# A change to a kernel

A Trainium2 kernel in raw Bass. Each change is traced through the code before it is run; then its result is given, and at the end why.

## The inputs

From the reference program:

~~~python
kernel_name = 'mk_gnn_resnorm_d1_gnn_r32_bc97b8'
_drawn_inputs = setup_inputs
def setup_inputs(seed: int=0):
    np.random.seed(seed)
    _w = jnp.asarray
    def _rec_inputs():
        import jax
        import jax.numpy as jnp
        _gk = jax.random.key(seed)
        x = -0.000202 + 1 * jax.random.normal(jax.random.fold_in(_gk, 1), (3125, 128), jnp.float32)
        _s = jax.random.randint(jax.random.fold_in(_gk, 2), (50000,), 0, 3125, jnp.int32)
        _d = jax.random.randint(jax.random.fold_in(_gk, 3), (50000,), 0, 3125, jnp.int32)
        _loop = jnp.arange(3125, dtype=jnp.int32)
        src = jnp.concatenate([_s, _d, _loop])
        dst = jnp.concatenate([_d, _s, _loop])
        _o = jnp.argsort(dst, stable=True)
        src = src[_o]
        dst = dst[_o]
        edge_attr_16 = -1.40915e-05 + 1.00011 * jax.random.normal(jax.random.fold_in(_gk, 12), (103125, 16), jnp.float32)
        return (x, src, dst, edge_attr_16)
    x, src, dst, edge_attr_16 = _rec_inputs()
    def _L0_gnn_setup():
        import jax, jax.numpy as jnp
        import numpy as np
        N_NODES = 50000
        N_EDGES = 20000
        HIDDEN = 128
        EDGE_FEATS = 16
        NUM_LAYERS = 4
        NUM_GRAPHS = 64
        LN_EPS = 1e-05
        key = jax.random.key(seed)
        ks = jax.random.split(key, 12)
        s = 1.0 / np.sqrt(HIDDEN)
        se = 1.0 / np.sqrt(EDGE_FEATS)
        return {'x': jax.random.normal(ks[0], (N_NODES, HIDDEN), jnp.float32), 'batch_index': jnp.sort(jax.random.randint(ks[1], (N_NODES,), 0, NUM_GRAPHS)), 'edge_index': jax.random.randint(ks[2], (2, N_EDGES), 0, N_NODES), 'edge_attr': jax.random.normal(ks[3], (N_EDGES, EDGE_FEATS), jnp.float32), 'We': jax.random.uniform(ks[4], (EDGE_FEATS, HIDDEN), jnp.float32, -se, se), 'be': jax.random.uniform(ks[5], (HIDDEN,), jnp.float32, -se, se), 'W1': jax.random.uniform(ks[6], (NUM_LAYERS, HIDDEN, HIDDEN), jnp.float32, -s, s), 'b1': jax.random.uniform(ks[7], (NUM_LAYERS, HIDDEN), jnp.float32, -s, s), 'W2': jax.random.uniform(ks[8], (NUM_LAYERS, HIDDEN, HIDDEN), jnp.float32, -s, s), 'b2': jax.random.uniform(ks[9], (NUM_LAYERS, HIDDEN), jnp.float32, -s, s), 'ln_g': jnp.ones((NUM_LAYERS, HIDDEN), jnp.float32), 'ln_b': jnp.zeros((NUM_LAYERS, HIDDEN), jnp.float32)}
    _L0_gnn_all = _L0_gnn_setup()
    _L0_gnn_in = {k: v for k, v in _L0_gnn_all.items() if k in ('We', 'be', 'W1', 'b1', 'W2', 'b2', 'ln_g', 'ln_b')}
    del _L0_gnn_all
    return {'x': x, 'src': src, 'dst': dst, 'edge_attr_16': edge_attr_16, 'L0_gnn_We': _L0_gnn_in['We'], 'L0_gnn_be': _L0_gnn_in['be'], 'L0_gnn_W1': _L0_gnn_in['W1'], 'L0_gnn_b1': _L0_gnn_in['b1'], 'L0_gnn_W2': _L0_gnn_in['W2'], 'L0_gnn_b2': _L0_gnn_in['b2'], 'L0_gnn_ln_g': _L0_gnn_in['ln_g'], 'L0_gnn_ln_b': _L0_gnn_in['ln_b']}
def setup_inputs(seed=0):
    import zlib
    import numpy as np
    out = dict(_drawn_inputs(seed))
    spreads = {'L0_gnn_ln_g': (1.0, 0.2), 'L0_gnn_ln_b': (0.0, 0.1)}
    factors = {'L0_gnn_b1': 8.0, 'L0_gnn_b2': 8.0}
    for name, (base, spread) in spreads.items():
        noise = np.random.default_rng([zlib.crc32(name.encode()), seed]).standard_normal(out[name].shape)
        drawn = base * np.exp(spread * noise) if base else spread * noise
        out[name] = jnp.asarray(drawn.astype(out[name].dtype))
    for name, factor in factors.items():
        out[name] = (out[name] * factor).astype(out[name].dtype)
    return out
~~~

## The kernel

This version passes the check below. Parts that the changes do not touch are left out, as marked.

~~~python
import concourse.bass as bass
from concourse import mybir
from contextlib import ExitStack
F32 = mybir.dt.float32
BF16 = mybir.dt.bfloat16
FP8 = mybir.dt.float8e4
U8 = mybir.dt.uint8
I32 = mybir.dt.int32
ALU = mybir.AluOpType
ACT = mybir.ActivationFunctionType
AX = mybir.AxisListType
NODES, HID = 3125, 128
# ... lines 13 to 15 left out
P = 128
NB = 125
BLOCKS = NODES // NB
BPG = 5
GROUPS = BLOCKS // BPG
GN = NB * BPG
GF = BPG * HID
GA, GB = 3 * NB, 2 * NB
EPP = 29
CE = P * EPP
CHUNKS = -(-EDGES // CE)
TAIL0 = EDGES - CE
OVERLAP = (CHUNKS - 1) * CE - TAIL0
DIRECT = 6
SORTED = EPP - DIRECT
SPARE = 1
FILLED = BLOCKS + SPARE
FETCHED = SPARE + DIRECT
TILES = FILLED + DIRECT
SLOTS = P * TILES
SORT_SLOTS = P * FILLED
ROWS = SORT_SLOTS + P * SORTED
REC = 20
TB = 4
BATCHES = -(-TILES // TB)
ACT_BATCHES = BLOCKS // TB
RING = 4
AHEAD = 2
WIN = 128
ZW = NODES + WIN
WINDOWS = -(-NODES // WIN)
PAIRS = CHUNKS // 2
# ... lines 48 to 54 stand in the diff
    def at(self, base):
        self.base, self.n = base, 0
    def __call__(self, ins):
        self.n += 1
        ins.then_inc(self.sem, 1)
        self.eng.wait_ge(self.sem, self.base + self.n)
def gnn_kernel(nc, x, src, dst, attr, we, be, w1, b1, w2, b2, ln_g, ln_b, out):
    ctx = ExitStack()
    with ctx:
        def sb(name, shape, dt=F32):
            return ctx.enter_context(nc.sbuf_tensor(name, shape, dt))
        def sem(name):
            return ctx.enter_context(nc.semaphore(name))
        table = nc.dram_tensor("table", (NODES, HID), F32, kind="Internal").ap()
        records = nc.dram_tensor("records", (CHUNKS * ROWS, REC), F32, kind="Internal").ap()
# ... lines 70 to 74 left out
        before = sb("before", [P, P], BF16)
        before_f = sb("before_f", [P, P])
        iota_i = sb("iota_i", [P, P], I32)
        iota_f = sb("iota_f", [P, P])
# ... lines 79 to 81 left out
        iota1 = sb("iota1", [P, WIN])
# ... lines 83 to 87 left out
        we_stack = sb("we_stack", [STACK, HID], BF16)
# ... lines 89 to 99 left out
        EC = CHUNKS * EPP
        src_i = sb("src_i", [P, EC], I32)
        dst_i = sb("dst_i", [P, EC], I32)
        block_f = sb("block_f", [P, EC])
# ... lines 104 to 112 left out
        first_i = sb("first_i", [1, CHUNKS], I32)
        first_all = sb("first_all", [P, CHUNKS])
        own = sb("own", [P, SORTED, BLOCKS], BF16)
        run = [sb(f"run{n}", [P, 16 + SORTED, BLOCKS], BF16) for n in range(2)]
        rank_w = sb("rank_w", [P, SORTED, BLOCKS])
        rank1 = sb("rank1", [P, SORTED])
        over = sb("over", [P, SORTED])
        orun = [sb(f"orun{n}", [P, 16 + SORTED]) for n in range(2)]
        otot = sb("otot", [P, 1], BF16)
        rr = sb("rr", [P, SORTED])
# ... lines 123 to 130 left out
        row_i = [sb(f"row_i{n}", [P, SORTED], I32) for n in range(2)]
        rec = [sb(f"rec{n}", [P, EPP, REC]) for n in range(2)]
# ... lines 133 to 136 left out
        targets = sb("targets", [P, CHUNKS * TILES + TB])
        spare_src = sb("spare_src", [P, (CHUNKS + 1) * FETCHED], I32)
        stack_now = [sb(f"stack_now{n}", [STACK, SLOTS], BF16) for n in range(2)]
        pick_now = [sb(f"pick_now{n}", [NB, BLOCKS * P], FP8) for n in range(2)]
        spare_now = [sb(f"spare_now{n}", [P, FETCHED], I32) for n in range(2)]
        gath = [sb(f"gath{n}", [P, FETCHED * HID]) for n in range(2)]
        msg = [sb(f"msg{n}", [P, TB * HID]) for n in range(RING)]
        hot = [sb(f"hot{n}", [P, TB, WIN]) for n in range(RING)]
# ... lines 145 to 147 left out
        parts = sb("parts", [NB, 3, GROUPS * GF], BF16)
# ... lines 149 to 158 left out
        g_attr = rec[0][:, :, :].rearrange("p t w -> p (t w)")[:, 0:EPP * FEATS]
        g_src = sb("g_src", [P, 1], I32)
        g_dst = sb("g_dst", [P, 1])
        g_feat = sb("g_feat", [P, FEATS])
        g_cols = sb("g_cols", [FEATS, P])
        g_rows = gath[0][:, 0:HID]
        g_msg = msg[0][:, 0:HID]
        g_hot = hot[0][:, 0, :]
        psum = ctx.enter_context(nc.psum_tensor("psum", [P, 8 * 512], F32))
# ... lines 168 to 173 stand in the diff
        s_x = sem("x_loaded")
        s_we = sem("we_loaded")
        s_par = sem("params_loaded")
        s_cleared = sem("records_cleared")
        s_prep = sem("prep_steps")
        s_prep_pe = sem("prep_products")
        s_masked = sem("overlap_masked")
        s_attr = [sem(f"attr_loaded{n}") for n in range(2)]
        s_rank = sem("rank_steps")
        s_tot = sem("totals_ready")
        s_pre = sem("totals_before")
        s_row = sem("rows_ready")
        s_scat = [sem(f"records_scattered{n}") for n in range(2)]
# ... lines 187 to 192 left out
        s_pick = sem("picks_ready")
        s_strp = sem("stack_transposed")
        s_stc = sem("stack_copied")
# ... lines 196 to 198 left out
        s_str = [sem(f"stream_loaded{n}") for n in range(2)]
        s_staged = [sem(f"spare_staged{n}") for n in range(2)]
        s_gath = [sem(f"rows_gathered{n}") for n in range(2)]
        s_sum = sem("sums_ready")
        s_act = sem("messages_ready")
        s_left = sem("spare_messages_ready")
        s_leftstep = sem("spare_sums_ready")
# ... lines 206 to 212 stand in the diff
        s_z2p = sem("update_summed")
        s_z2 = sem("update_taken")
        s_upd = sem("update_steps")
        s_var = sem("variance_ready")
        s_std = sem("deviation_ready")
        s_h = sem("h_ready")
        s_tab = sem("table_rows_ready")
        s_parts = sem("parts_ready")
# ... lines 221 to 223 left out
        s_htr = sem("h_transposed")
        s_zc = sem("sums_started")
# ... lines 226 to 249 left out
        def apart(eng):
            eng.sem_inc(s_apart, 1)
# ... lines 252 to 261 left out
        def _(sp):
            for rows, e in ((dst_i, dst), (src_i, src)):
                last = (CHUNKS - 1) * EPP
                sp.dma_start(rows[:, 0:last].rearrange("p (k t) -> p k t", t=EPP),
                             e[0:(CHUNKS - 1) * CE].rearrange("(k p t) -> p k t", p=P, t=EPP)).then_inc(s_ends, 16)
# ... lines 267 to 298 left out
            with sp.Fori(0, PAIRS - 2) as i:
                for s in range(2):
                    read_slots(i * 2 + s, s, i + 1)
                    sp.wait_ge(s_slot, (i * 2 + s + 1) * 32)
                    sp.dma_start(rec[s][:, :, 0:FEATS], attr_of(i * 2 + s + 2)).then_inc(s_attr[s], 16)
            for s in range(2):
                read_slots(CHUNKS - 4 + s, s, PAIRS - 1)
                sp.wait_ge(s_slot, (CHUNKS - 3 + s) * 32)
                sp.dma_start(rec[s][:, :, 0:FEATS], attr_of(CHUNKS - 2 + s)).then_inc(s_attr[s], 16)
# ... lines 308 to 312 left out
            with sp.Fori(0, LAYERS) as l:
# ... lines 314 to 320 left out
                with sp.If(l < LAYERS - 1):
                    with sp.Fori(0, PAIRS) as i:
                        for s in range(2):
                            k = i * 2 + s
                            sp.wait_ge(s_sum, ((l + 1) * CHUNKS + k - 1) * BATCHES)
                            sp.dma_start(stack_now[s][:, :], stacks[bass.ds(k, 1)].rearrange("o a b -> (o a) b")).then_inc(s_str[s], 16)
                            sp.dma_start(pick_now[s][:, :].bitcast(U8), picks[bass.ds(k, 1)].rearrange("o a b -> (o a) b")).then_inc(s_str[s], 16)
# ... lines 328 to 333 left out
        def _(pool):
            G = nc.gpsimd
            G.memset(zeros[:, :], 0.0).then_inc(s_zero, 1)
# ... lines 337 to 341 left out
            G.memset(ones[:, :], 1.0).then_inc(s_const, 1)
            pool.wait_ge(s_const, 1)
            G.affine_select(out=ident[:, :], in_=ident[:, :], compare_op=ALU.not_equal, fill=1.0,
                            base=0, pattern=[[-1, P]], channel_multiplier=1)
            G.affine_select(out=before_f[:, :], in_=ones[:, :], compare_op=ALU.is_gt, fill=0.0,
                            base=0, pattern=[[1, P]], channel_multiplier=-1).then_inc(s_const, 1)
            last = slice((CHUNKS - 1) * EPP, EC)
            def mask(ap, fill):
                return G.affine_select(out=ap, in_=ap, compare_op=ALU.is_ge, fill=fill,
                                       base=-OVERLAP, pattern=[[1, EPP]], channel_multiplier=EPP)
            pool.wait_ge(s_masked, 1)
            mask(meta[:, last, 1], 0.0)
            mask(dst_f[:, last], NOWHERE).then_inc(s_masked, 1)
# ... lines 355 to 367 stand in the diff
                for t in range(FETCHED):
# ... lines 369 to 383 stand in the diff
            with pool.Fori(0, LAYERS) as l:
                with pool.If(0 < flag):
                    with pool.Fori(0, EC) as n:
                        pool.wait_ge(s_gtile, l * EC + n + 1)
                        apart(pool)
                        G.indirect_dma_start(out=g_rows, out_offset=None, in_=table,
                                             in_offset=bass.IndirectOffsetOnAxis(ap=g_src[:, 0:1], axis=0)).then_inc(s_ggath, 16)
                n = (l + 1) * GROUPS
                for c in range(GROUPS + 2):
                    if c < GROUPS:
                        pool.wait_ge(s_h, n + c - GROUPS + 1)
                        G.tensor_tensor(out=tab_rows[:, c, :], in0=h_rows[:, c, :], in1=be_wide[:, :], op=ALU.add).then_inc(s_tab, 1)
                    if 1 <= c <= GROUPS:
                        cols = slice((c - 1) * GF, c * GF)
                        pool.wait_ge(s_parts, n + max(c - 2, 0))
                        pool.wait_ge(s_part1, n - GROUPS + c)
                        G.tensor_tensor(out=rest[c % 2][:, :], in0=tab_rows[:, c - 1, :], in1=parts[:, 0, cols], op=ALU.subtract).then_inc(s_rest, 1)
                    if c >= 2:
                        cols = slice((c - 2) * GF, (c - 1) * GF)
                        pool.wait_ge(s_part2, n - GROUPS + c - 1)
                        G.tensor_tensor(out=parts[:, 2, cols], in0=rest[(c - 1) % 2][:, :], in1=parts[:, 1, cols], op=ALU.subtract).then_inc(s_parts, 1)
# ... lines 405 to 410 left out
        def start_sums(act, c, count):
            act.wait_ge(s_htr, count)
            nc.scalar.copy(z_cols[:, c * GN:(c + 1) * GN].rearrange("p (b n) -> p b n", b=BPG),
                           blocks(p_tr[:, 0:GF])[:, :, 0:NB]).then_inc(s_zc, 1)
        @blk.scalar
        def _(act):
# ... lines 417 to 419 left out
            def relu_batches(c, last_step):
                for b in range(ACT_BATCHES):
                    act.wait_ge(s_sc, c * BATCHES + b + 1)
                    act.wait_ge(s_sum, c * BATCHES + b + 1)
                    S.activation(msg[b % RING][:, :], bank(b % RING), ACT.Relu).then_inc(s_act, 1)
                    if b == 1:
                        last_step()
            def save_chunk(k, s):
                for b in range(4):
                    act.wait_ge(s_strp, k * 4 + b + 1)
                    lo, hi = b * 8, min(b * 8 + 8, TILES)
                    S.copy(stack_now[s][:, lo * P:hi * P], bank(2 + b % 2).bitcast(BF16)[0:STACK, 0:(hi - lo) * P]).then_inc(s_stc, 1)
                act.wait_ge(s_stc, (k + 1) * 4)
                act.dma_start(stacks[bass.ds(k, 1)].rearrange("o a b -> (o a) b"), stack_now[s][:, :]).then_inc(s_saved, 16)
                act.wait_ge(s_pick, (k + 1) * 7)
                act.dma_start(picks[bass.ds(k, 1)].rearrange("o a b -> (o a) b"), pick_now[s][:, :].bitcast(U8)).then_inc(s_saved, 16)
# ... lines 436 to 488 left out
        def _(dve):
            V = nc.vector
            TT = V.tensor_tensor
# ... lines 492 to 497 left out
            dve.sem_inc(s_slotfree, 1)
            dve.sem_inc(s_savefree, 2)
            dve.sem_inc(s_left, 1)
            dve.sem_inc(s_added, 2)
            dve.sem_inc(s_gfree, 1)
            dve.sem_inc(s_gz, 1)
# ... lines 504 to 527 left out
            dve.sem_inc(s_masked, 1)
            prep(V.tensor_copy(tmp_a[:, :], src_i[:, :]))
            prep(V.tensor_scalar(tmp_i[:, :], tmp_a[:, :], 1.0 / NB, 0.5 / NB - 0.5, ALU.mult, ALU.add))
            prep(V.tensor_copy(block_f[:, :], tmp_i[:, :]))
            prep(V.scalar_tensor_tensor(out=tmp_a[:, :], in0=block_f[:, :], scalar=-float(NB), in1=tmp_a[:, :], op0=ALU.mult, op1=ALU.add))
            prep(V.tensor_scalar(tmp_b[:, :], tmp_a[:, :], 0.0, None, ALU.is_lt))
            prep(V.scalar_tensor_tensor(out=tmp_b[:, :], in0=tmp_a[:, :], scalar=float(NB), in1=tmp_b[:, :], op0=ALU.is_ge, op1=ALU.subtract))
            TT(out=block_f[:, :], in0=block_f[:, :], in1=tmp_b[:, :], op=ALU.add)
            prep(V.scalar_tensor_tensor(out=tmp_a[:, :], in0=tmp_b[:, :], scalar=-float(NB), in1=tmp_a[:, :], op0=ALU.mult, op1=ALU.add))
            dve.wait_ge(s_masked, 2)
            V.tensor_copy(meta[:, :, 2].bitcast(I32), src_i[:, :])
            V.tensor_scalar(meta[:, :, 0], tmp_a[:, :], 1.0, None, ALU.add).then_inc(s_masked, 1)
# ... lines 540 to 558 stand in the diff
                for n, d in enumerate((1, 2, 4, 8, 16)):
                    a, b = orun[n % 2], orun[1 - n % 2]
# ... lines 561 to 569 stand in the diff
                rank(TT(out=rr[:, :], in0=rr[:, :], in1=rank1[:, :], op=ALU.add))
                TT(out=most[:, :], in0=most[:, :], in1=rr[:, :], op=ALU.max)
                V.tensor_scalar(bad_f[:, :], rr[:, :], float(P + 1), None, ALU.is_ge)
                rank(V.scalar_tensor_tensor(out=row_f[:, :], in0=rr[:, :], scalar=float(FILLED), in1=tile_f[:, :], op0=ALU.mult, op1=ALU.add))
                V.scalar_tensor_tensor(out=bad_f[:, :], in0=rank1[:, :], scalar=1.0, in1=bad_f[:, :], op0=ALU.is_lt, op1=ALU.add)
                rank(V.tensor_scalar(up[:, :], row_f[:, :], -1.0, float(SORT_SLOTS + FILLED), ALU.mult, ALU.add))
                V.tensor_scalar(row_f[:, :], row_f[:, :], -float(FILLED), None, ALU.add)
                rank(TT(out=up[:, :], in0=up[:, :], in1=lost_f[:, :], op=ALU.add))
                rank(TT(out=up[:, :], in0=up[:, :], in1=bad_f[:, :], op=ALU.mult))
                rank(TT(out=row_f[:, :], in0=row_f[:, :], in1=up[:, :], op=ALU.add))
                V.tensor_copy(rec[s][:, :, FEATS:REC].bitcast(I32), meta[:, bass.ds(k * EPP, EPP), :].bitcast(I32))
                TT(out=row_i[s][:, :], in0=row_f[:, :], in1=base_f[:, edges], op=ALU.add).then_inc(s_row, 1)
                assert rank.n == RANK_STEPS, rank.n
            UNPACK_STEPS = 4
            unp = Chain(dve, s_unp)
            def unpack_chunk(k, s):
# ... lines 586 to 591 left out
                V.tensor_copy(local_b[:, :], slots[:, 0:BLOCKS, FEATS]).then_inc(s_local, 1)
# ... lines 593 to 599 left out
                dve.sem_inc(s_stackrows, 1)
                V.tensor_copy(targets[:, bass.ds(k * TILES, TILES)], slots[:, :, FEATS + 1])
                V.tensor_copy(spare_now[s][:, :], slots[:, BLOCKS:TILES, FEATS + 2].bitcast(I32)).then_inc(s_staged[s], 1)
                V.tensor_copy(spare_src[:, bass.ds(k * FETCHED, FETCHED)], slots[:, BLOCKS:TILES, FEATS + 2].bitcast(I32)).then_inc(s_slotfree, 1)
                for b in range(7):
                    lo, hi = b * 4 * P, min(b * 4 + 4, BLOCKS) * P
                    dve.wait_ge(s_bc, k * 7 + b + 1)
                    apart(dve)
                    V.tensor_scalar(pick_now[s][:, lo:hi], bank(4 + b % 2)[0:NB, 0:hi - lo], part1[0:NB, 0:1], None, ALU.is_equal,
                                    saturate=False).then_inc(s_pick, 1)
# ... lines 610 to 617 stand in the diff
            prep(V.tensor_copy(wr[:, 1, :], we_stack[:, :]))
            prep(TT(out=wr[:, 3, :], in0=wr[:, 0, :], in1=wr[:, 1, :], op=ALU.subtract))
            prep(V.tensor_copy(we_stack[:, :], wr[:, 3, :]))
            prep(V.tensor_copy(wr[:, 2, :], we_stack[:, :]))
            prep(TT(out=wr[:, 3, :], in0=wr[:, 3, :], in1=wr[:, 2, :], op=ALU.subtract))
            for part in range(3):
                V.memset(part_sel[:, part:part + 1], 0.0)
            prep(V.tensor_scalar(part_sel[:, 3:4], part_f[0:STACK, :], 0.0, None, ALU.mult))
# ... lines 626 to 635 left out
            prep(V.tensor_copy(be_wide[:, :].rearrange("p (b f) -> p b f", b=BPG), be_all[:, :].unsqueeze(1).to_broadcast((NB, BPG, HID))))
            for c in range(GROUPS):
                cols = slice(c * GF, (c + 1) * GF)
                V.tensor_copy(h_rows[:, c, :], x_rows[:, c, :])
                TT(out=tab_rows[:, c, :], in0=x_rows[:, c, :], in1=be_wide[:, :], op=ALU.add).then_inc(s_tab, 1)
                dve.wait_ge(s_tab, c + 1)
                prep(V.tensor_copy(parts[:, 0, cols], tab_rows[:, c, :]))
                prep(TT(out=zn[:, :], in0=tab_rows[:, c, :], in1=parts[:, 0, cols], op=ALU.subtract))
# ... lines 644 to 686 stand in the diff
            V.tensor_copy(spare_src[:, CHUNKS * FETCHED:], spare_src[:, 0:FETCHED])
            dve.wait_ge(s_prep_pe, 4)
            V.tensor_reduce(flag_f[:, 0:1], first_row[0:1, CHUNKS:2 * CHUNKS], axis=AX.X, op=ALU.max)
            prep(V.tensor_reduce(flag_f[:, 1:2], bank(0)[0:1, 0:P], axis=AX.X, op=ALU.max))
            prep(V.tensor_scalar(flag_f[:, 0:1], flag_f[:, 0:1], float(WIN), None, ALU.is_ge))
            prep(V.tensor_scalar(flag_f[:, 1:2], flag_f[:, 1:2], float(SPARE * P + 1), None, ALU.is_ge))
            TT(out=flag_i[:, :], in0=flag_f[:, 0:1], in1=flag_f[:, 1:2], op=ALU.add).then_inc(s_flag, 1)
# ... lines 694 to 697 left out
            def statistics(z, count):
                for b in range(BPG):
                    last = V.bn_stats(stats[:, b, :], z[:, b * HID:(b + 1) * HID])
                upd(last)
                apart(dve)
                for b in range(BPG):
                    last = V.bn_aggr(mv[:, b, :], stats[:, b, :])
                last.then_inc(s_var, 1)
                dve.wait_ge(s_std, count)
                upd(V.reciprocal(rstd[:, :], std[:, :]))
            with dve.Fori(0, LAYERS) as l:
                with dve.If(0 < flag):
# ... lines 710 to 714 left out
                    with dve.Fori(0, CHUNKS) as k:
                        dve.wait_ge(s_gattr, (l * CHUNKS + k + 1) * 16)
                        apart(dve)
                        with dve.Fori(0, EPP) as t:
                            n = l * EC + k * EPP + t
                            gen.at(n)
                            at = k * EPP + t
                            V.tensor_copy(g_feat[:, :], g_attr[:, bass.ds(t * FEATS, FEATS)])
                            V.tensor_copy(g_dst[:, :], dst_f[:, bass.ds(at, 1)])
                            V.tensor_copy(g_src[:, :], src_i[:, bass.ds(at, 1)]).then_inc(s_gtile, 1)
                            dve.wait_ge(s_gtr, n + 1)
                            V.tensor_copy(g_cols[:, :], bank(0)[0:FEATS, 0:P]).then_inc(s_gcols, 1)
# ... lines 727 to 730 left out
                            with dve.Fori(0, WINDOWS) as w:
                                m = n * WINDOWS + w
                                V.tensor_scalar(g_hot, iota_f[:, :], g_dst[:, 0:1], None, ALU.is_equal).then_inc(s_ghot, 1)
                                dve.wait_ge(s_gwin, m + 1)
                                V.tensor_scalar(g_dst[:, :], g_dst[:, :], -float(WIN), None, ALU.add)
                                TT(out=z_cols[:, bass.ds(w * WIN, WIN)], in0=z_cols[:, bass.ds(w * WIN, WIN)], in1=p_win[0][:, 0:WIN],
                                   op=ALU.add).then_inc(s_gadd, 1)
# ... lines 738 to 740 left out
                for c in range(GROUPS):
# ... lines 742 to 746 left out
                    for b in range(BPG):
                        row = slice(b * HID, (b + 1) * HID)
                        last = V.scalar_tensor_tensor(out=zn[:, row], in0=z[:, row], scalar=mv[:, b, 0:1],
                                                      in1=g_all[:, bass.ds(l * HID, HID)], op0=ALU.subtract, op1=ALU.mult)
                    upd(last)
                    dve.sem_inc(s_z2, 1)
                    for b in range(BPG):
                        row = slice(b * HID, (b + 1) * HID)
                        last = V.scalar_tensor_tensor(out=zn[:, row], in0=zn[:, row], scalar=rstd[:, b:b + 1],
                                                      in1=b_all[:, bass.ds(l * HID, HID)], op0=ALU.mult, op1=ALU.add)
                    upd(last)
                    V.scalar_tensor_tensor(out=h_rows[:, c, :], in0=zn[:, :], scalar=0.0, in1=h_rows[:, c, :],
                                           op0=ALU.max, op1=ALU.add).then_inc(s_h, 1)
                    assert upd.n == UPD_STEPS
                with dve.If(l < LAYERS - 1):
                    dve.wait_ge(s_zc, (l + 2) * GROUPS)
# ... lines 763 to 768 left out
            for c in range(GROUPS):
# ... lines 770 to 773 left out
                for b in range(BPG):
                    row = slice(b * HID, (b + 1) * HID)
                    last = V.tensor_scalar(x_rows[:, c, row], z2[:, row], mv[:, b, 0:1], rstd[:, b:b + 1], ALU.subtract, ALU.mult)
                last.then_inc(s_final, 1)
        @blk.tensor
        def _(pe):
            T = nc.tensor
            def transpose_h(rows):
                for b in range(BPG):
                    last = T.transpose(p_tr[:, b * HID:b * HID + NB], rows[:, b * HID:(b + 1) * HID], ident[0:NB, 0:NB])
                last.then_inc(s_htr, 1)
# ... lines 785 to 787 left out
            T.transpose(bank(0)[0:CHUNKS, P:2 * P], ends[:, 1, :], ident[:, :]).then_inc(s_prep_pe, 1)
            pe.wait_ge(s_prep, 5)
            T.transpose(bank(1)[0:1, 0:CHUNKS], span[:, 0:1], ident[0:CHUNKS, 0:CHUNKS])
            T.transpose(bank(1)[0:1, CHUNKS:2 * CHUNKS], span[:, 2:3], ident[0:CHUNKS, 0:CHUNKS]).then_inc(s_prep_pe, 1)
            pe.wait_ge(s_prep, 6)
            T.matmul(bank(0)[:, 0:CHUNKS], ones[0:1, :], first_row[0:1, 0:CHUNKS], start=True, stop=True).then_inc(s_prep_pe, 1)
            pe.wait_ge(s_x, 16 * (GROUPS + 1))
            for c in range(GROUPS):
                if c:
# ... lines 797 to 807 stand in the diff
                    if b >= 2:
                        pe.wait_ge(s_pick, k * 7 + b - 1)
                    for j in range(b * 4, min(b * 4 + 4, BLOCKS)):
                        last = T.matmul(bank(4 + b % 2)[:, (j % 4) * P:(j % 4 + 1) * P], local_b[:, j:j + 1].to_broadcast((P, P)),
                                        ident_b[:, :], start=True, stop=True)
                    last.then_inc(s_bc, 1)
                pe.wait_ge(s_stackrows, k + 1)
                for b in range(4):
                    if b >= 2:
                        pe.wait_ge(s_stc, k * 4 + b - 1)
                    for j in range(b * 8, min(b * 8 + 8, TILES)):
                        last = T.transpose(bank(2 + b % 2).bitcast(BF16)[0:STACK, (j % 8) * P:(j % 8 + 1) * P],
# ... lines 820 to 875 stand in the diff
            flag = pe.value_load(flag_i[0:1, 0:1])
            with pe.Fori(0, LAYERS) as l:
                with pe.If(0 < flag):
                    for c in range(GROUPS):
                        pe.wait_ge(s_gz, l * GROUPS + c + 1)
                        for b in range(BPG):
                            last = T.transpose(p_tr[:, b * HID:b * HID + NB], h_rows[:, c, b * HID:(b + 1) * HID], ident[0:NB, 0:NB])
                        last.then_inc(s_gtrh, 1)
                    with pe.Fori(0, EC) as t:
                        n = l * EC + t
                        pe.wait_ge(s_gtile, n + 1)
                        T.transpose(bank(0)[0:FEATS, 0:P], g_feat[:, :], ident[:, :]).then_inc(s_gtr, 1)
                        pe.wait_ge(s_gcols, n + 1)
                        T.matmul(bank(1)[:, 0:HID], g_cols[:, :], we_f[:, :], start=True, stop=True).then_inc(s_gterm, 1)
                        pe.wait_ge(s_gmsg, n + 1)
                        apart(pe)
                        with pe.Fori(0, WINDOWS) as w:
                            pe.wait_ge(s_ghot, n * WINDOWS + w + 1)
                            T.matmul(p_win[0][:, 0:WIN], g_msg, g_hot, start=True, stop=True).then_inc(s_gwin, 1)
# ... lines 895 to 904 left out
                for c in range(GROUPS):
# ... lines 906 to 909 left out
                    for b in range(BPG):
                        T.matmul(z[:, b * HID:(b + 1) * HID], hid[:, b * NB:(b + 1) * NB], w_now[:, HID:2 * HID], start=True, stop=False)
                        last = T.matmul(z[:, b * HID:(b + 1) * HID], ones[0:1, 0:NB], b2_row[0:1, bass.ds(l * HID, HID)],
                                        start=False, stop=True)
                    last.then_inc(s_z2p, 1)
                    if c + 1 < GROUPS:
                        hidden(c + 1)
                    if c:
                        pe.wait_ge(s_h, n + c)
                        pe.wait_ge(s_zc, n + GROUPS + c - 1)
                        transpose_h(h_rows[:, c - 1, :])
                pe.wait_ge(s_h, n + GROUPS)
# ... lines 922 to 933 stand in the diff
    import numpy as _np
    import concourse.bacc as _bacc
    from concourse import mybir as _mybir
    from concourse.bass_utils import run_bass_kernel_spmd as _run
    nc = _bacc.Bacc("TRN2", target_bir_lowering=False, num_devices=1)
    arrays, args = {}, []
    for name in _INS:
# ... lines 941 to 947 left out
~~~

## The check

Each version is built for the chip and then run in the instruction-level simulator with its race detector on. The run must end, and the outputs must be finite and agree with the reference within bounds. A version can fail by a data race, a semaphore race, a deadlock, NaN or inf, wrong values, a read of memory that it has not written, or a refusal by the build. The simulator fills memory that was never written with NaN and refuses most reads of bytes that still belong to an earlier tile.

## Change 1, to the kernel above

~~~diff
--- before.py
+++ after.py
@@ -48,7 +48,7 @@
 STACK = 6 * FEATS
 NO_BLOCK, NOWHERE = 31.0, -1.0e6
 assert CHUNKS == 2 * PAIRS and GROUPS * BPG == BLOCKS and BLOCKS == ACT_BATCHES * TB + 1
-assert SPARE == 1 and BATCHES == ACT_BATCHES + 2 and BATCHES % RING == 0
+assert SPARE == 1 and BATCHES == ACT_BATCHES + 2 == 8 and BATCHES % RING == 0
 class Chain:
     def __init__(self, eng, sem):
         self.eng, self.sem, self.base, self.n = eng, sem, 0, 0
@@ -168,6 +168,7 @@
         bank = lambda n, m=1: psum[:, n * 512:(n + m) * 512]
         p_hid, p_z2, p_tr = bank(0, 2), [bank(2, 2), bank(4, 2)], bank(6, 2)
         p_win = [bank(4), bank(5)]
+        p_before = [bank(6), bank(7)]
         s_const = sem("consts_made")
         s_zero = sem("zeros_made")
         s_ends = sem("ends_loaded")
@@ -206,7 +207,7 @@
         s_hot = sem("one_hot_ready")
         s_sc = sem("batch_scattered")
         s_added = sem("window_added")
-        s_start = sem("edge_stage_starts")
+        s_again = sem("first_targets_again")
         s_wnow = sem("weights_staged")
         s_hidp = sem("hidden_summed")
         s_hid = sem("hidden_ready")
@@ -355,13 +356,19 @@
             pool.wait_ge(s_masked, 3)
             mask(block_f[:, last], NO_BLOCK).then_inc(s_masked, 1)
             pool.wait_ge(s_cleared, 16)
-            def scatter_records(k, s, use):
+            def scatter_records(s, tiles):
+                for t in tiles:
+                    G.indirect_dma_start(out=records, out_offset=bass.IndirectOffsetOnAxis(ap=row_i[s][:, t:t + 1], axis=0),
+                                         in_=rec[s][:, t, :], in_offset=None).then_inc(s_scat[s], 16)
+            def records_there(k, s, use):
                 pool.wait_ge(s_attr[s], use * 16)
                 pool.wait_ge(s_row, k + 1)
                 apart(pool)
-                for t in range(SORTED):
-                    G.indirect_dma_start(out=records, out_offset=bass.IndirectOffsetOnAxis(ap=row_i[s][:, t:t + 1], axis=0),
-                                         in_=rec[s][:, t, :], in_offset=None).then_inc(s_scat[s], 16)
+            def scatter_and_gather(k, s, use, use_before):
+                records_there(k, s, use)
+                scatter_records(s, range(0, SORTED // 2))
+                gather_spare(1 - s, use_before)
+                scatter_records(s, range(SORTED // 2, SORTED))
             def gather_spare(s, use):
                 pool.wait_ge(s_staged[s], use)
                 apart(pool)
@@ -369,15 +376,13 @@
                     G.indirect_dma_start(out=gath[s][:, t * HID:(t + 1) * HID], out_offset=None, in_=table,
                                          in_offset=bass.IndirectOffsetOnAxis(ap=spare_now[s][:, t:t + 1], axis=0),
                                          ).then_inc(s_gath[s], 16)
-            scatter_records(0, 0, 1)
+            records_there(0, 0, 1)
+            scatter_records(0, range(SORTED))
             pool.wait_ge(s_table, 16 * GROUPS)
             with pool.Fori(0, PAIRS - 1) as i:
-                scatter_records(i * 2 + 1, 1, i + 1)
-                gather_spare(0, i + 1)
-                scatter_records(i * 2 + 2, 0, i + 2)
-                gather_spare(1, i + 1)
-            scatter_records(CHUNKS - 1, 1, PAIRS)
-            gather_spare(0, PAIRS)
+                scatter_and_gather(i * 2 + 1, 1, i + 1, i + 1)
+                scatter_and_gather(i * 2 + 2, 0, i + 2, i + 1)
+            scatter_and_gather(CHUNKS - 1, 1, PAIRS, PAIRS)
             gather_spare(1, PAIRS)
             pool.wait_ge(s_flag, 1)
             flag = pool.value_load(flag_i[0:1, 0:1])
@@ -540,19 +545,21 @@
             dve.wait_ge(s_masked, 4)
             RANK_STEPS = 24
             rank = Chain(dve, s_rank)
-            def rank_chunk(k, s):
+            def rank_own(k, s):
                 rank.at(k * RANK_STEPS)
-                edges = bass.ds(k * EPP, SORTED)
-                own_in = block_f[:, edges].unsqueeze(2).to_broadcast((P, SORTED, BLOCKS))
-                TT(out=own[:, :, :], in0=own_in, in1=iota_f[:, 0:BLOCKS].unsqueeze(1).to_broadcast((P, SORTED, BLOCKS)), op=ALU.is_equal)
-                rank(TT(out=run[0][:, 16:, :], in0=own_in, in1=iota_f[:, 0:BLOCKS].unsqueeze(1).to_broadcast((P, SORTED, BLOCKS)), op=ALU.is_equal))
-                for n, d in enumerate((1, 2, 4, 8, 16)):
-                    a, b = run[n % 2], run[1 - n % 2]
+                own_in = block_f[:, bass.ds(k * EPP, SORTED)].unsqueeze(2).to_broadcast((P, SORTED, BLOCKS))
+                block_no = iota_f[:, 0:BLOCKS].unsqueeze(1).to_broadcast((P, SORTED, BLOCKS))
+                TT(out=own[:, :, :], in0=own_in, in1=block_no, op=ALU.is_equal)
+                rank(TT(out=run[0][:, 16:, :], in0=own_in, in1=block_no, op=ALU.is_equal))
+            def rank_run(steps):
+                for n in steps:
+                    d, a, b = 1 << n, run[n % 2], run[1 - n % 2]
                     rank(TT(out=b[:, 16:, :], in0=a[:, 16:, :], in1=a[:, 16 - d:16 - d + SORTED, :], op=ALU.add))
-                dve.sem_inc(s_tot, 1)
+            def rank_blocks(k, s):
                 dve.wait_ge(s_pre, 2 * k + 1)
-                rank(TT(out=rank_w[:, :, :], in0=run[1][:, 16:, :], in1=bank(0)[:, 0:BLOCKS].unsqueeze(1).to_broadcast((P, SORTED, BLOCKS)), op=ALU.add))
+                rank(TT(out=rank_w[:, :, :], in0=run[1][:, 16:, :], in1=p_before[0][:, 0:BLOCKS].unsqueeze(1).to_broadcast((P, SORTED, BLOCKS)), op=ALU.add))
                 rank(TT(out=rank_w[:, :, :], in0=rank_w[:, :, :], in1=own[:, :, :], op=ALU.mult))
+            def rank_over(k, s):
                 rank(V.tensor_reduce(rank1[:, :], rank_w[:, :, :], axis=AX.X, op=ALU.add))
                 V.tensor_scalar(over[:, :], rank1[:, :], float(P + 1), None, ALU.is_ge)
                 rank(V.tensor_scalar(orun[0][:, 16:], rank1[:, :], float(P + 1), None, ALU.is_ge))
@@ -561,9 +568,11 @@
                     rank(TT(out=b[:, 16:], in0=a[:, 16:], in1=a[:, 16 - d:16 - d + SORTED], op=ALU.add))
                 rank(V.tensor_copy(otot[:, :], orun[1][:, 16 + SORTED - 1:16 + SORTED]))
                 dve.sem_inc(s_tot, 1)
+            def rank_rows(k, s):
+                edges = bass.ds(k * EPP, SORTED)
                 dve.wait_ge(s_pre, 2 * k + 2)
                 V.tensor_scalar(tile_f[:, :], block_f[:, edges], -1.0, float(BLOCKS), ALU.mult, ALU.add)
-                rank(V.scalar_tensor_tensor(out=rr[:, :], in0=orun[1][:, 16:], scalar=bank(1)[:, 0:1], in1=rank1[:, :], op0=ALU.add, op1=ALU.subtract))
+                rank(V.scalar_tensor_tensor(out=rr[:, :], in0=orun[1][:, 16:], scalar=p_before[1][:, 0:1], in1=rank1[:, :], op0=ALU.add, op1=ALU.subtract))
                 TT(out=tile_f[:, :], in0=tile_f[:, :], in1=over[:, :], op=ALU.mult)
                 rank(TT(out=rr[:, :], in0=rr[:, :], in1=over[:, :], op=ALU.mult))
                 TT(out=tile_f[:, :], in0=tile_f[:, :], in1=block_f[:, edges], op=ALU.add)
@@ -610,8 +619,13 @@
                 assert unp.n == UNPACK_STEPS
             V.tensor_scalar(iota1[:, :], iota_f[:, :], 1.0, None, ALU.add)
             prep(V.tensor_scalar(part1[:, :], part_f[:, :], 1.0, None, ALU.add))
-            rank_chunk(0, 0)
-            rank_chunk(1, 1)
+            for k in range(2):
+                rank_own(k, k)
+                rank_run(range(5))
+                dve.sem_inc(s_tot, 1)
+                rank_blocks(k, k)
+                rank_over(k, k)
+                rank_rows(k, k)
             dve.wait_ge(s_we, 16 * (1 + STACK // FEATS))
             wr = we_rows
             prep(V.tensor_copy(we_stack[:, :], wr[:, 0, :]))
@@ -644,43 +658,78 @@
                 prep(V.tensor_copy(parts[:, 1, cols], zn[:, :]))
                 TT(out=parts[:, 2, cols], in0=zn[:, :], in1=parts[:, 1, cols], op=ALU.subtract).then_inc(s_parts, 1)
                 dve.wait_ge(s_parts, c + 1)
-            def edge_chunk(k, s, c, use):
-                node = dve.value_load(first_i[0:1, bass.ds(k, 1)], min_val=0, max_val=NODES - 1)
-                for b in range(BATCHES):
-                    n = min(TB, TILES - b * TB)
-                    dve.wait_ge(s_sc, c * BATCHES + b + 1)
-                    TT(out=hot[b % RING][:, 0:n, :], in0=iota1[:, :].unsqueeze(1).to_broadcast((P, n, WIN)),
-                       in1=targets[:, bass.ds(k * TILES + b * TB, n)].unsqueeze(2).to_broadcast((P, n, WIN)),
-                       op=ALU.is_equal).then_inc(s_hot, 1)
-                    if b < ACT_BATCHES:
-                        continue
-                    own_cols = HID * (BLOCKS - b * TB) if b == ACT_BATCHES else 0
-                    at = HID * (b * TB - BLOCKS) + own_cols
-                    dve.wait_ge(s_gath[s], use * (16 * FETCHED))
-                    dve.wait_ge(s_sum, c * BATCHES + b + 1)
-                    m = msg[b % RING]
-                    if own_cols:
-                        V.tensor_scalar(m[:, 0:own_cols], bank(b % RING)[:, 0:own_cols], 0.0, None, ALU.max)
-                    TT(out=m[:, own_cols:n * HID], in0=bank(b % RING)[:, own_cols:n * HID],
-                       in1=gath[s][:, at:at + n * HID - own_cols], op=ALU.add).then_inc(s_leftstep, 1)
-                    dve.wait_ge(s_leftstep, c * 2 + (b - ACT_BATCHES + 1))
-                    V.tensor_scalar(m[:, own_cols:n * HID], m[:, own_cols:n * HID], 0.0, None, ALU.max).then_inc(s_left, 1)
+            def one_hot(k, c, b):
+                n = min(TB, TILES - b * TB)
+                dve.wait_ge(s_sc, c * BATCHES + b + 1)
+                TT(out=hot[b % RING][:, 0:n, :], in0=iota1[:, :].unsqueeze(1).to_broadcast((P, n, WIN)),
+                   in1=targets[:, bass.ds(k * TILES + b * TB, n)].unsqueeze(2).to_broadcast((P, n, WIN)),
+                   op=ALU.is_equal).then_inc(s_hot, 1)
+            def fetched(s, c, b, use):
+                n = min(TB, TILES - b * TB)
+                own_cols = HID * (BLOCKS - b * TB) if b == ACT_BATCHES else 0
+                at = HID * (b * TB - BLOCKS) + own_cols
+                dve.wait_ge(s_gath[s], use * (16 * FETCHED))
+                dve.wait_ge(s_sum, c * BATCHES + b + 1)
+                m = msg[b % RING]
+                if own_cols:
+                    V.tensor_scalar(m[:, 0:own_cols], bank(b % RING)[:, 0:own_cols], 0.0, None, ALU.max)
+                TT(out=m[:, own_cols:n * HID], in0=bank(b % RING)[:, own_cols:n * HID],
+                   in1=gath[s][:, at:at + n * HID - own_cols], op=ALU.add).then_inc(s_leftstep, 1)
+                dve.wait_ge(s_leftstep, c * 2 + (b - ACT_BATCHES + 1))
+                V.tensor_scalar(m[:, own_cols:n * HID], m[:, own_cols:n * HID], 0.0, None, ALU.max).then_inc(s_left, 1)
+            def add_window(s, c, node):
                 dve.wait_ge(s_sc, (c + 1) * BATCHES + RING)
                 TT(out=z_cols[:, bass.ds(node, WIN)], in0=z_cols[:, bass.ds(node, WIN)], in1=p_win[s][:, 0:WIN],
                    op=ALU.add).then_inc(s_added, 1)
                 dve.wait_ge(s_added, c + 3)
                 apart(dve)
+            def first_node(k):
+                return dve.value_load(first_i[0:1, bass.ds(k, 1)], min_val=0, max_val=NODES - 1)
+            def edge_chunk(k, s, c, use):
+                node = first_node(k)
+                for b in range(1, BATCHES):
+                    one_hot(k, c, b)
+                    if b >= ACT_BATCHES:
+                        fetched(s, c, b, use)
+                one_hot(k + 1, c + 1, 0)
+                add_window(s, c, node)
             dve.wait_ge(s_zc, GROUPS)
             with dve.Fori(0, PAIRS - 1) as i:
                 for s in range(2):
                     k = i * 2 + s
+                    node = first_node(k)
                     unpack_chunk(k, s)
-                    rank_chunk(k + 2, s)
-                    edge_chunk(k, s, k, i + 1)
+                    one_hot(k, k, 0)
+                    rank_own(k + 2, s)
+                    one_hot(k, k, 1)
+                    rank_run(range(0, 2))
+                    one_hot(k, k, 2)
+                    rank_run(range(2, 4))
+                    one_hot(k, k, 3)
+                    rank_run(range(4, 5))
+                    dve.sem_inc(s_tot, 1)
+                    one_hot(k, k, 4)
+                    rank_blocks(k + 2, s)
+                    one_hot(k, k, 5)
+                    rank_over(k + 2, s)
+                    one_hot(k, k, 6)
+                    rank_rows(k + 2, s)
+                    fetched(s, k, 6, i + 1)
+                    one_hot(k, k, 7)
+                    fetched(s, k, 7, i + 1)
+                    add_window(s, k, node)
             for s in range(2):
                 k = CHUNKS - 2 + s
+                node = first_node(k)
                 unpack_chunk(k, s)
-                edge_chunk(k, s, k, PAIRS)
+                for b in range(BATCHES):
+                    one_hot(k, k, b)
+                    if b >= ACT_BATCHES:
+                        fetched(s, k, b, PAIRS)
+                add_window(s, k, node)
+            V.tensor_copy(targets[:, CHUNKS * TILES:], targets[:, 0:TB]).then_inc(s_again, 1)
+            dve.wait_ge(s_again, 1)
+            one_hot(0, CHUNKS, 0)
             n_prep = prep.n
             V.tensor_reduce(most1[:, :], most[:, :], axis=AX.X, op=ALU.max).then_inc(s_tot, 1)
             dve.wait_ge(s_slotfree, CHUNKS + 1)
@@ -797,11 +846,12 @@
                     pe.wait_ge(s_zc, c)
                 transpose_h(x_rows[:, c, :])
             pe.wait_ge(s_prep, 7)
-            def rank_products(k):
+            def blocks_before(k):
                 pe.wait_ge(s_tot, 2 * k + 1)
-                T.matmul(bank(0)[:, 0:BLOCKS], before[:, :], run[1][:, 16 + SORTED - 1, :], start=True, stop=True).then_inc(s_pre, 1)
+                T.matmul(p_before[0][:, 0:BLOCKS], before[:, :], run[1][:, 16 + SORTED - 1, :], start=True, stop=True).then_inc(s_pre, 1)
+            def over_before(k):
                 pe.wait_ge(s_tot, 2 * k + 2)
-                T.matmul(bank(1)[:, 0:1], before[:, :], otot[:, :], start=True, stop=True).then_inc(s_pre, 1)
+                T.matmul(p_before[1][:, 0:1], before[:, :], otot[:, :], start=True, stop=True).then_inc(s_pre, 1)
             def unpack_products(k):
                 pe.wait_ge(s_local, k + 1)
                 for b in range(7):
@@ -820,56 +870,62 @@
                                            stack_rows[:, j, :], ident_b[:, :])
                     last.then_inc(s_strp, 1)
             pe.sem_inc(s_sc, RING)
-            def edge_chunk(s, c, parts_base):
-                def sums(b):
-                    if parts_base is not None and b < ACT_BATCHES:
-                        pe.wait_ge(s_parts, parts_base + min((b + 1) * TB - 1, BLOCKS - 1) // BPG + 1)
-                        apart(pe)
-                    for j in range(b * TB, min((b + 1) * TB, TILES)):
-                        to = bank(b % RING)[:, (j - b * TB) * HID:(j - b * TB + 1) * HID]
-                        if j < BLOCKS:
-                            for part in range(3):
-                                T.matmul(to, pick_now[s][:, j * P:(j + 1) * P], parts[:, part, j * HID:(j + 1) * HID],
-                                         start=(part == 0), stop=False)
-                        last = T.matmul(to, stack_now[s][:, j * P:(j + 1) * P], we_stack[:, :], start=(j >= BLOCKS), stop=True)
-                    last.then_inc(s_sum, 1)
-                def scatter(b):
-                    pe.wait_ge(s_hot, c * BATCHES + b + 1)
-                    if b < ACT_BATCHES:
-                        pe.wait_ge(s_act, c * ACT_BATCHES + b + 1)
-                    else:
-                        pe.wait_ge(s_left, c * 2 + (b - ACT_BATCHES) + 2)
-                    for j in range(b * TB, min((b + 1) * TB, TILES)):
-                        m = j - b * TB
-                        last = T.matmul(p_win[s][:, 0:WIN], msg[b % RING][:, m * HID:(m + 1) * HID], hot[b % RING][:, m, :],
-                                        start=(j == 0), stop=(j == TILES - 1))
-                    last.then_inc(s_sc, 1)
-                sums(0)
-                for b in range(1, BATCHES):
-                    sums(b)
-                    if b == 1:
+            def sums(b, s, parts_base):
+                if parts_base is not None and b < ACT_BATCHES:
+                    pe.wait_ge(s_parts, parts_base + min((b + 1) * TB - 1, BLOCKS - 1) // BPG + 1)
+                    apart(pe)
+                for j in range(b * TB, min((b + 1) * TB, TILES)):
+                    to = bank(b % RING)[:, (j - b * TB) * HID:(j - b * TB + 1) * HID]
+                    if j < BLOCKS:
+                        for part in range(3):
+                            T.matmul(to, pick_now[s][:, j * P:(j + 1) * P], parts[:, part, j * HID:(j + 1) * HID],
+                                     start=(part == 0), stop=False)
+                    last = T.matmul(to, stack_now[s][:, j * P:(j + 1) * P], we_stack[:, :], start=(j >= BLOCKS), stop=True)
+                last.then_inc(s_sum, 1)
+            def scatter(b, s, c):
+                pe.wait_ge(s_hot, c * BATCHES + b + 1)
+                if b < ACT_BATCHES:
+                    pe.wait_ge(s_act, c * ACT_BATCHES + b + 1)
+                else:
+                    pe.wait_ge(s_left, c * 2 + (b - ACT_BATCHES) + 2)
+                for j in range(b * TB, min((b + 1) * TB, TILES)):
+                    m = j - b * TB
+                    last = T.matmul(p_win[s][:, 0:WIN], msg[b % RING][:, m * HID:(m + 1) * HID], hot[b % RING][:, m, :],
+                                    start=(j == 0), stop=(j == TILES - 1))
+                last.then_inc(s_sc, 1)
+            def edge_chunk(s, c, parts_base=None, next_loaded=None, ranked=None):
+                for b in range(BATCHES):
+                    if b + AHEAD < BATCHES:
+                        sums(b + AHEAD, s, parts_base)
+                    elif next_loaded is not None:
+                        if b + AHEAD == BATCHES:
+                            pe.wait_ge(s_str[1 - s], next_loaded)
+                            apart(pe)
+                        sums(b + AHEAD - BATCHES, 1 - s, None)
+                    if b == 0:
                         pe.wait_ge(s_added, c + 1)
-                    scatter(b - 1)
-                scatter(BATCHES - 1)
-            rank_products(0)
-            rank_products(1)
+                    scatter(b, s, c)
+                    if ranked is not None and b == 3:
+                        blocks_before(ranked)
+                    if ranked is not None and b == 5:
+                        over_before(ranked)
+            for k in range(2):
+                blocks_before(k)
+                over_before(k)
             pe.wait_ge(s_parts, GROUPS)
-            with pe.Fori(0, PAIRS - 1) as i:
-                for s in range(2):
-                    k = i * 2 + s
-                    unpack_products(k)
-                    rank_products(k + 2)
-                    pe.wait_ge(s_row, k + 3)
-                    pe.wait_ge(s_stc, (k + 1) * 4)
-                    pe.wait_ge(s_pick, (k + 1) * 7)
-                    apart(pe)
-                    edge_chunk(s, k, None)
-            for s in range(2):
-                k = CHUNKS - 2 + s
+            def sort_and_edge_chunk(k, s, ranked):
                 unpack_products(k)
                 pe.wait_ge(s_stc, (k + 1) * 4)
                 pe.wait_ge(s_pick, (k + 1) * 7)
-                edge_chunk(s, k, None)
+                apart(pe)
+                for b in range(AHEAD):
+                    sums(b, s, None)
+                edge_chunk(s, k, ranked=ranked)
+            with pe.Fori(0, PAIRS - 1) as i:
+                for s in range(2):
+                    sort_and_edge_chunk(i * 2 + s, s, i * 2 + s + 2)
+            for s in range(2):
+                sort_and_edge_chunk(CHUNKS - 2 + s, s, None)
             pe.wait_ge(s_tot, 2 * CHUNKS + 1)
             T.transpose(bank(0)[0:1, 0:P], most1[:, :], ident[:, :]).then_inc(s_prep_pe, 1)
             pe.wait_ge(s_flag, 1)
@@ -922,12 +978,18 @@
                 pe.wait_ge(s_zc, n + 2 * GROUPS - 1)
                 transpose_h(h_rows[:, GROUPS - 1, :])
                 with pe.If(l < LAYERS - 1):
-                    with pe.Fori(0, PAIRS) as i:
-                        for s in range(2):
-                            c = (l + 1) * CHUNKS + i * 2 + s
-                            pe.wait_ge(s_str[s], (l * PAIRS + i + 1) * 32)
-                            apart(pe)
-                            edge_chunk(s, c, (l + 1) * GROUPS)
+                    base, use = (l + 1) * CHUNKS, l * PAIRS
+                    pe.wait_ge(s_str[0], (use + 1) * 32)
+                    apart(pe)
+                    for b in range(AHEAD):
+                        sums(b, 0, (l + 1) * GROUPS)
+                    edge_chunk(0, base, (l + 1) * GROUPS, (use + 1) * 32)
+                    edge_chunk(1, base + 1, None, (use + 2) * 32)
+                    with pe.Fori(1, PAIRS - 1) as i:
+                        edge_chunk(0, base + i * 2, None, (use + i + 1) * 32)
+                        edge_chunk(1, base + i * 2 + 1, None, (use + i + 2) * 32)
+                    edge_chunk(0, base + CHUNKS - 2, None, (use + PAIRS) * 32)
+                    edge_chunk(1, base + CHUNKS - 1)
 _INS = ["x", "src", "dst", "edge_attr_16", "L0_gnn_We", "L0_gnn_be", "L0_gnn_W1", "L0_gnn_b1", "L0_gnn_W2", "L0_gnn_b2",
         "L0_gnn_ln_g", "L0_gnn_ln_b"]
 def kernel(**inputs):
~~~

### Trace

1. Hunks in order.
 - The assert now adds `== 8`.
 - `p_before = [bank(6), bank(7)]` is new.
 - Semaphore `s_start` becomes `s_again`.
 - Pool: the scatter is split in halves with the previous chunk's gather between (`row_i`, `rec`, `gath`, `s_scat`, `s_gath`).
 - DVE: `rank_chunk` is cut into `rank_own/run/blocks/over/rows`, which read `p_before` instead of banks 0 and 1.
 - DVE edge stage: cut into `one_hot`, `fetched`, `add_window`; batch 0's one-hot is made a chunk early in the layers; the tail of `targets` is written.
 - PE: rank products go to `p_before`, `sums` runs AHEAD = 2, and the wait on `s_row` goes.
 - PE layers: sums cross chunk borders, with waits on `s_str`.

2. Constants: CE = 3712, CHUNKS = 28, PAIRS = 14, SORTED = 23, TILES = 32, BATCHES = 8, ACT_BATCHES = 6. The assert holds: 6 + 2 = 8.

3. Pool order. Can the gather inside a scatter block? For k = 1 the pool waits for `s_staged[0]` >= 1, from `unpack_chunk(0)`, which needs only chunk 0's records, all scattered before the loop. For k = 2 it needs `s_row` >= 3, from `rank_rows(2)` during DVE's chunk 0, and then `s_staged[1]` >= 1, from `unpack_chunk(1)`, whose records were scattered in full before. DVE's `fetched(0, 0, 6, 1)` needs the gather that sits inside chunk 1's scatter, whose rows were ranked in the prologue. For k = 27 the same holds with use 14. Rewriting `gath[s]` follows `s_staged[s]`, which DVE raises after the previous `fetched` of that slot. No cycle here.

4. Rank steps against scatters for k = 0. `one_hot(…,4)` waits for `s_sc` >= 5, which is 4 preset plus scatter(0); scatter(0) needs one-hot 0 and relu 0. `rank_blocks` waits for `s_pre`, which PE issues after scatter(3) and which needs one-hots 0 to 3. `rank_rows` needs the product after scatter(5); one-hot 5 is already out. `fetched(…,6)` needs sums(6), issued at b = 4. `one_hot(…,7)` waits for scatter(3). `add_window` waits for `s_sc` >= 12, all eight scatters. Chunk 25 has the same shape. The chain count stays 24, because the same `rank(...)` calls are only regrouped, and `1 << n` gives 1, 2, 4, 8, 16.

5. Is `targets` complete before `one_hot(k, k, 0)`, now that the rank chain no longer stands between? The unpack's copy of `targets` has no increment. Yet DVE waits for `s_bc` up to k*7+7, and PE's b >= 2 products wait for `s_pick` from picks that follow the copy on DVE's strict FIFO. A wait that stands on a later instruction's completion covers it.

6. Ring of banks 0 to 3. `sums(b+2)` writes the bank of batch b-2, whose reader was waited for through `s_act` or `s_left` in scatter(b-2), already issued. Across chunks, at b = 6 the next sums(0) writes bank 0, last read by relu 4, and scatter(4) waited for it. At b = 7, bank 1 was read by relu 5, also waited for. In the sort loop banks 2 and 3 hold the stack transposes, and `s_stc` is waited for before sums. Banks 0 and 1 no longer hold rank products, so the removed `s_row` wait is not needed there.

7. Layer loads. SP refills `stack_now[s]` for chunk k after `s_sum` reaches (base+k-1)*8, the end of chunk k-2's sums, which is independent of the lookahead. `s_str[1]` for base+1 is (use+1)*32 and for base+0's successor the code passes `(use + 1) * 32`; in the loop slot 0 waits for use+i+2 before chunk 2i+2. Both agree with one 32 per pair. The last call passes no next load.

8. The early one-hot at the end of a layer reads `targets[:, 896:900]`, inside the 900 columns and written by the new copy, which `s_again` covers. The tile indices match chunk 0. `g_hot` aliases `hot[0]`, but only in the branch under `flag`.

9. New place of the rank products: who uses banks 6 and 7 besides? `p_tr = bank(6, 2)`. `transpose_h` writes `p_tr[:, b * HID:b * HID + NB]`, and `start_sums` on ScalarE reads `blocks(p_tr[:, 0:GF])`, 640 columns: all of bank 6 and 128 columns of bank 7. It then raises `s_zc`.

10. Run the prologue on PE. For c = 1 to 4 it waits for `s_zc` >= c and then transposes group c. After c = 4 `s_htr` is raised for the fifth time, and the next lines are `pe.wait_ge(s_prep, 7)` and then, from `blocks_before(0)`, `pe.wait_ge(s_tot, 1)`. The matmul writes `p_before[0][:, 0:BLOCKS]`: bank 6, columns 0 to 24, partitions 0 to 127. PE's highest wait on `s_zc` so far is 4; ScalarE's fifth copy reads those same columns.

11. Does `s_prep` >= 7 or `s_tot` >= 1 carry ScalarE's fifth copy? Both come from DVE. DVE's printed waits before its first `s_tot` increment are on `s_masked`, fed by Pool, and on its own chains. Its `dve.wait_ge(s_zc, GROUPS)` stands after both prologue ranks and the parts loop. The hidden DVE setup lines cannot be read, but that printed wait is the one DVE makes for the fifth copy. Pool's printed waits before that point name `s_const`, `s_masked` and its own set-up.

12. Does anything else close it? `over_before(0)` writes bank 7 column 0; `p_tr` column 512 is element 0 of group block 4, which the copy reads too. In the earlier version the products went to banks 0 and 1, which no ScalarE copy of `p_tr` touches, so the missing fifth wait did not matter. The later `transpose_h` calls are safe, because `s_tot` >= 57 follows DVE's last read of `p_before`.

13. The Trainium skill's PSUM page says two engines on one bank and quadrant at once raise a collision, reads included, and that the guard must go by bank. Here a TensorE write overwrites columns that ScalarE may still be reading. The first DVE read of bank 6 in `rank_blocks(0, 0)` is equally unordered with that copy.

14. Weighing. The pipelines of steps 3 to 8 close without a cycle or a stale read. Steps 9 to 12 leave a write to bank 6 with no wait on the fifth `s_zc`, on every run. Timing may often separate the two, so values would likely be right, but the order is missing, and the race detector should report ScalarE's read against PE's write in the prologue. The forecast is a data race.

Verdict before the run: it fails with a data race (chance of passing: 10 in 100).

### Result

The version failed with a data race.

~~~text
PsumBankConflict: PSUM bank conflict (core 0): PE WRITE(psum) and the earlier Activation READ(psum) both use PSUM bank 6, partitions 0-31, and nothing orders them: the earlier instruction is Activation instruction #5 and engine PE is only synchronized with Activation instructions through #4.
Prior Instruction I-894 : ACT TensorCopy wait:S[h_transposed]>=5 out=[dt.float32@z_cols_set+2500:[[3253, 128], [1, 625]]] in=[dt.float32@psum_set+3072:[[4096, 128], [128, 5], [1, 125]]]  update:S[sums_started]++1
Current Instruction I-3233 :  PE Matmult wait:S[totals_ready]>=1 out=[dt.float32@psum_set+3072:[[4096, 128], [1, 25]]] in=[dt.bfloat16@run1_set+950:[[975, 128], [1, 25]], dt.bfloat16@before_set:[[128, 128], [1, 128]]] start_tensor_calc=True stop_tensor_calc=True tile_size=(128, 128) tile_position=(0, 0)  update:S[totals_before]++1
~~~

## Trying a fix

Steps 10 to 12 found this: Activation instruction #5 is the copy behind `h_transposed` >= 5, reading `psum` from column 3072, bank 6; PE knows Activation only through #4. PE's matmul behind `totals_ready` >= 1 overwrites it. PE must first wait for the fifth `s_zc`.

~~~diff
--- before.py
+++ after.py
@@ -910,4 +910,5 @@
                     if ranked is not None and b == 5:
                         over_before(ranked)
+            pe.wait_ge(s_zc, GROUPS)
             for k in range(2):
                 blocks_before(k)
~~~

The wait puts every prologue product after all five copies, in banks 6 and 7 alike, and DVE inherits the order through `s_pre`. The fifth copy needs only `s_htr` >= 5, raised earlier on PE, and its place as instruction #5 suggests ScalarE reaches it early, so a cycle is unlikely. A sixth increment of `s_zc` needs a later transpose. The remaining risk is a second fault in the reordered pipeline. Chance of passing: 85 in 100.

The patched version passed the check.

The run confirms that the fifth wait removes the reported conflict and that no other fault shows in the simulator; the patched version was not run on a chip. The patch cures the fault and keeps the whole change. It gives up only the overlap of the first prologue products with ScalarE's fifth copy. That ScalarE reaches this copy early rested partly on left-out lines; the passing run bears out that no deadlock follows.

## Why change 1 failed

The Trainium skill's PSUM page sets the rule: two engines are kept apart by bank and quadrant, reads included, and sharing a bank through a second name does not loosen that. Before the change the prologue products went to banks 0 and 1, which the copies of `p_tr` do not read, so the four waits were enough.

On a chip, an overlap would raise `PSUM_COLLISION`. A product landing before the read would also put wrong starting sums in `z_cols`. How often the two would meet is not run.

The trace in hindsight. The forecast of a data race was right, and steps 10 and 11 decided it. Step 9 overcounts the copy: with `[:, :, 0:NB]` it reads 625 columns, 500 in bank 6 and 125 in bank 7, not all 640; columns 0 to 24 are among them, so the forecast stands. Step 11 rested partly on left-out DVE set-up lines and said so; the message's "only synchronized with Activation instructions through #4" settles that doubt. Step 12's bank 7 overlap is not named by the message, but the same added wait covers it. The patched version keeps the pipelines of steps 3 to 8 unchanged, so its pass supports their closings on the simulated schedule. It does not test step 8's `flag` branch if that branch was not taken.

To carry over. When a product moves to a PSUM bank that another name already covers, list that name's last read or write on each other engine in the same quadrants. Check that the product is ordered after it, by its own wait or through another engine's, since a reuse loop that waits for c = 1 to GROUPS - 1 leaves the last one open.
